# A change to a kernel

A Trainium2 kernel in raw Bass. Each change is traced through the code before it is run; then its result is given, and at the end why.

## The inputs

From the reference program:

~~~python
kernel_name = 'mk_xattn_ffn_d1_seqx_r8_068f8f'
~~~

The reference program's inputs, by name, type and shape:

~~~text
x: float32 [8, 128, 512]
ctx_4096: float32 [8, 128, 512]
L0_xattn_Wq: float32 [512, 4096]
L0_xattn_Wk: float32 [512, 512]
L0_xattn_Wv: float32 [512, 512]
L0_xattn_Wo: float32 [4096, 512]
L0_ffn_w_gate: float32 [1376, 512]
L0_ffn_w_up: float32 [1376, 512]
L0_ffn_w_down: float32 [512, 1376]
~~~

## The kernel

This version passes the check below. Parts that the changes do not touch are left out, as marked.

~~~python
from contextlib import ExitStack
import concourse.bass as bass
from concourse import mybir
F32 = mybir.dt.float32
F16 = mybir.dt.float16
I32 = mybir.dt.int32
ALU = mybir.AluOpType
ACT = mybir.ActivationFunctionType
AX = mybir.AxisListType
P = 128
B, T, H = 8, 128, 512
TOK = B * T
HC = H // P
NG, GH, D = 4, 8, 128
FF = 1376
FT = -(-FF // P)
BLK = 32
QUADS = 16
UNITS = 3 * FT
X_SCALE = 2.0 ** 6
W_SCALE = 2.0 ** 10
QKV_SCALE = 2.0 ** 6
P_SCALE = 2.0 ** 12
PROJ_OUT = QKV_SCALE / (X_SCALE * W_SCALE)
HEAD_OUT = QKV_SCALE / (P_SCALE * QKV_SCALE)
WO_OUT = 1.0 / (QKV_SCALE * W_SCALE)
SCORE = float(D) ** -0.5 / QKV_SCALE ** 2
QMAX = 65535.0
ROUND1 = 1.5 * 2.0 ** 23
SIG_STEPS = 65536.0
WMAX = 7.0
KB = 256
LATE = 12
P_ACT = range(5, 10)
OQ_AT = (0, 5, FT)
X2_AT = {12: (0, 1), 13: (2, 3), 14: (4, 5), 15: (6,)}
def last(g):
    return isinstance(g, int) and g == NG - 1
def build(nc, x, ctx_t, wq, wk, wv, wo, w_units, w_ready, out):
    stack = ExitStack()
    with stack:
        arena = stack.enter_context(nc.sbuf_tensor("arena", [P, 204 * KB], F32))
        def f32(kb, n):
            return arena[:, kb * KB:kb * KB + n]
        def f16(kb, n):
            return arena[:, kb * KB:kb * KB + n // 2].bitcast(F16)
        def small(name, shape, dt=F32):
            return stack.enter_context(nc.sbuf_tensor(name, shape, dt))
        def sem(name):
            return stack.enter_context(nc.semaphore(name))
# ... lines 51 to 53 left out
        wq_s = f16(96, 8192).rearrange("p (r c n) -> p r c n", r=2, c=HC)
        wo_s = f16(112, 16384).rearrange("p (b r h n) -> p b r h n", b=2, r=2, h=GH)
        q_s = f16(144, 8192).rearrange("p (b r h t) -> p b r h t", b=2, r=2, h=GH)
        p_s = f32(160, 1024).rearrange("p (h t) -> p h t", h=4)
        pt_s = f16(164, 2048).rearrange("p (r c t) -> p r c t", r=2, c=2)
        o_s = f16(168, 1024).rearrange("p (r t) -> p r t", r=2)
        wq_raw = f32(170, 1024).rearrange("p (s c n) -> p s c n", s=2, c=HC)
        wo_raw = f32(174, 1024).rearrange("p (s n) -> p s n", s=2)
# ... lines 62 to 66 left out
        xln = f32(144, 4096).rearrange("p (b h) -> p b h", b=B)
        wkv_raw = f32(96, 4096).rearrange("p (m c n) -> p m c n", m=2, c=HC)
        wkv_s = f16(128, 8192).rearrange("p (m r c n) -> p m r c n", m=2, r=2, c=HC)
        wgu = f16(0, 2 * FT * 1024).rearrange("p (u r n) -> p u r n", u=2 * FT, r=2)
        xln2 = f32(48, 4096).rearrange("p (b h) -> p b h", b=B)
        x2t = f32(80, 4096).rearrange("p (c t) -> p c t", c=HC)
        xq = f16(44, 8192).rearrange("p (r c t) -> p r c t", r=2, c=HC)
        up = f32(60, FT * TOK).rearrange("p (t n) -> p t n", t=FT)
        gate = f32(104, FT * TOK).rearrange("p (t n) -> p t n", t=FT)
        oq = f16(104, 2 * FT * TOK).rearrange("p (r t n) -> p r t n", r=2, t=FT)
# ... lines 77 to 79 left out
        ident = small("ident", [P, P])
        warm = small("warm", [P, 512], F16)
        nraw = small("nraw", [P, 4])
        nmax = small("nmax", [P, 4])
        psums = small("psums", [P, 4])
        rsum = small("rsum", [P, 4])
        mhalf = small("mhalf", [P, B])
        bn = small("bn", [P, B, 6])
        mv = small("mv", [P, B, 2])
# ... lines 89 to 98 left out
        worst_all = small("worst_all", [P, 2, 2])
        qc = small("qc", [P, 5, 12])
        QX, QG, QU, QP, QO = range(5)
        banks = [stack.enter_context(nc.psum_tensor(f"bank{i}", [P, 512], F32)) for i in range(8)]
        SC, TR, OB, YB, QB, WB = 0, 2, 4, 5, 6, 7
        ctx_loaded = [sem(f"ctx_loaded{c}") for c in range(HC + 1)]
        wk_loaded = [sem(f"wk_loaded{c}") for c in range(HC)]
        wv_loaded, x_loaded = sem("wv_loaded"), sem("x_loaded")
# ... lines 107 to 109 left out
        wg_loaded, wu_loaded, wd_loaded = sem("wg_loaded"), sem("wu_loaded"), sem("wd_loaded")
# ... lines 111 to 118 left out
        wq_hi, wq_lo, wo_hi, wo_lo = sem("wq_hi"), sem("wq_lo"), sem("wo_hi"), sem("wo_lo")
        pool_passed, sp_passed, nraw_out = sem("pool_passed"), sem("sp_passed"), sem("nraw_out")
        sc_mm, max_out, exp_out, rsum_out, norm_out = (sem(n) for n in ("sc_mm", "max_out", "exp_out", "rsum_out", "norm_out"))
        tr_mm, pt_hi, tr_free = sem("tr_mm"), sem("pt_hi"), sem("tr_free")
        pv_mm, o_hi, o_lo = sem("pv_mm"), sem("o_hi"), sem("o_lo")
        wo_mm, y_add = sem("wo_mm"), sem("y_add")
        q_mm, q_hi, q_lo = sem("q_mm"), sem("q_hi"), sem("q_lo")
# ... lines 126 to 147 left out
        ready_d = w_ready.rearrange("u p n -> p u n")
        block = stack.enter_context(nc.Block())
        @block.sync
        def _(sp):
# ... lines 152 to 157 left out
            def load_wq(g, j):
                n = g * GH + j
                if not (isinstance(g, int) and g == 0 and j < 2):
                    sp.wait_ge(wq_lo, n - 1)
                    sp.sem_inc(sp_passed, 1)
                sp.dma_start(wq_raw[:, j % 2], wq_d[:, :, bass.ds(n * D, D)]).then_inc(wq_loaded[j % 2], 16)
# ... lines 164 to 173 left out
            def load_unit(g, k):
                sp.wait_ge(w_norm, g * FT + k + 1)
                sp.sem_inc(sp_passed, 1)
                sp.dma_start(f_raw, units_d[:, bass.ds(g * FT + k, 1), :].rearrange("p a n -> p (a n)")).then_inc(f_loaded, 16)
            def store_unit(g, k):
                sp.wait_ge(w_lo, g * FT + k + 2)
                sp.sem_inc(sp_passed, 1)
                sp.dma_start(ready_d[:, bass.ds(g * FT + k, 1), :].rearrange("p a n -> p (a n)"),
                             f_out[:, k % 2].rearrange("p r n -> p (r n)")).then_inc(w_stored[k % 2], 16)
            for s in w_stored:
                sp.sem_inc(s, 16)
            with sp.Fori(0, NG - 1) as g:
                load_unit(g, 0)
                for k in range(QUADS):
                    if k < GH:
                        load_wo(g + 1, k)
                    if k == 7:
                        load_wq(g + 1, 0)
                        load_wq(g + 1, 1)
                    if 9 <= k <= 11:
                        load_wq(g + 1, 2 * (k - 8))
                        load_wq(g + 1, 2 * (k - 8) + 1)
                    if 1 <= k <= FT:
                        store_unit(g, k - 1)
                    if k < FT - 1:
                        load_unit(g, k + 1)
            for j, s in enumerate(w_stored):
                sp.wait_ge(s, 16 + 16 * (NG - 1) * ((FT + 1 - j) // 2))
            sp.wait_ge(pv_mm, 2 * QUADS + 1)
            wgu_flat = wgu.rearrange("p u r n -> p u (r n)")
            sp.dma_start(wgu_flat[:, 0:FT], ready_d[:, 0:FT]).then_inc(wg_loaded, 16)
            sp.dma_start(wgu_flat[:, FT:2 * FT], ready_d[:, FT:2 * FT]).then_inc(wu_loaded, 16)
            sp.wait_ge(wo_mm, NG * QUADS + 1)
            sp.dma_start(wd_s.rearrange("p u r n -> p u (r n)"), ready_d[:, 2 * FT:UNITS]).then_inc(wd_loaded, 16)
            for b in range(B):
                sp.wait_ge(y_ready, b + 5)
                sp.dma_start(out_d[:, b, :], y[:, b, :]).then_inc(stored, 16)
            sp.wait_ge(stored, 16 * B)
        @block.tensor
        def _(pe):
# ... lines 214 to 269 left out
            def q_head(bank, h, pair, k):
                return three(banks[bank][:, (h % 2) * 256:(h % 2) * 256 + 256],
                             lambda r, c: wq_s[:, r, c, h * D:(h + 1) * D],
                             lambda r, c: src_t[:, 5, r, c, pair * 256:(pair + 1) * 256], HC)
            def scores(g, k, extra=0):
                t = g * QUADS + k
                if k % 4 < 2:
                    pe.wait_ge(q_lo, t + 2 + k % 4)
                b, hq, buf = k // 2, k % 2, (k // 4) % 2
                for j in range(2):
                    if not (isinstance(g, int) and g == 0 and k == 0):
                        pe.wait_ge(exp_out, 4 * t - 2 + 2 * j)
                    for hh in (2 * j, 2 * j + 1):
                        h = hq * 4 + hh
                        o = banks[SC + j][:, (hh % 2) * 256:(hh % 2) * 256 + 256].rearrange("p (u t) -> p u t", u=2)
                        for n, (i, r) in enumerate(((0, 0), (0, 1), (1, 0))):
                            mm = nc.tensor.matmul(o, q_s[:, buf, i, h, (b % 2) * P:(b % 2) * P + P],
                                                  kv5[:, g + 1, r, :, b * P:(b + 1) * P], start=n == 0, stop=n == 2)
                    mm.then_inc(sc_mm, 1)
            def transpose_p(g, k):
                t = g * QUADS + k
                pe.wait_ge(norm_out, t + 1)
                for c in range(2):
                    pe.wait_ge(tr_free, 2 * t + c + 1)
                    for hh in range(4):
                        mm = nc.tensor.transpose(banks[TR + c][:, hh * P:(hh + 1) * P], p_s[:, hh, c * P:(c + 1) * P], ident[:, :])
                    mm.then_inc(tr_mm, 1)
            def head_out(g, k):
                t, b = g * QUADS + k, k // 2
                for c in range(2):
                    pe.wait_ge(tr_free, 2 * t + c + 3)
                    for n, (i, r) in enumerate(((0, 0), (0, 1), (1, 0))):
                        mm = nc.tensor.matmul(banks[OB][:, :], kv[:, g + 1, 2 + i, (c * B + b) * P:(c * B + b + 1) * P],
                                              pt_s[:, r, c, :], start=c == 0 and n == 0, stop=c == 1 and n == 2)
                mm.then_inc(pv_mm, 1)
            def project(g, k):
                t, b, hq = g * QUADS + k, k // 2, k % 2
                if k == 0:
                    pe.wait_ge(wo_lo, g * GH + GH)
                if hq == 0:
                    pe.wait_ge(y_add, g * B + b + 1)
                par = g % 2
                pe.wait_ge(o_hi, t + 1)
                for hh in range(4):
                    for r in range(2):
                        nc.tensor.matmul(banks[YB][:, :], o_s[:, 0, hh * P:(hh + 1) * P], wo_s[:, par, r, hq * 4 + hh, :],
                                         start=hq == 0 and hh == 0 and r == 0, stop=False)
                pe.wait_ge(o_lo, t + 1)
                for hh in range(4):
                    mm = nc.tensor.matmul(banks[YB][:, :], o_s[:, 1, hh * P:(hh + 1) * P], wo_s[:, par, 0, hq * 4 + hh, :],
                                          start=False, stop=hq == 1 and hh == 3)
                mm.then_inc(wo_mm, 1)
# ... lines 322 to 328 left out
            def transpose_x2(b):
                pe.wait_ge(ln2_out, b + 1)
                if b >= 2:
                    pe.wait_ge(x2_copied, b - 1)
                for c in range(HC):
                    mm = nc.tensor.transpose(banks[QB + b % 2][:, c * P:(c + 1) * P], xln2[:, b, c * P:(c + 1) * P], ident[:, :])
                mm.then_inc(x2_mm, 1)
            def step(g, k):
                t = g * QUADS + k
                scores(*((g, k + 1) if k < QUADS - 1 else (g + 1, 0)))
                transpose_p(g, k)
                if not last(g) and 1 <= k <= FT:
                    transpose_w(g, k - 1)
                pair = (k // 4 + 1) % 4
                if k >= 12:
                    pe.wait_ge(wq_lo, g * GH + GH + 2 * (k % 4) + 2)
                pe.wait_ge(q_lo, t + 4)
                q_head(QB, 2 * (k % 4), pair, k)
                head_out(g, k)
                q_head(QB, 2 * (k % 4) + 1, pair, k).then_inc(q_mm, 1)
                project(g, k)
            def late_step(k):
                if k < QUADS - 1:
                    scores(NG - 1, k + 1)
                transpose_p(NG - 1, k)
                for b in X2_AT[k]:
                    transpose_x2(b)
                if k > LATE:
                    project(NG - 1, k - 1)
                head_out(NG - 1, k)
            for f in range(4):
                if f == 3:
                    pe.wait_ge(kv_free, 36)
                    scores(0, 0)
                pe.wait_ge(wq_lo, 2 * f + 2)
                if f == 0:
                    pe.wait_ge(xt_free, 12)
                if f >= 2:
                    pe.wait_ge(q_lo, f - 1)
                q_head(QB + f % 2, 2 * f, 0, 0)
                q_head(QB + f % 2, 2 * f + 1, 0, 0).then_inc(q_mm, 1)
            with pe.Fori(0, NG - 1) as g:
                for k in range(QUADS):
                    step(g, k)
# ... lines 373 to 380 left out
            def ffn_part(m, th, t, c):
                for n, (i, j) in enumerate(((0, 0), (0, 1), (1, 0))):
                    mm = nc.tensor.matmul(banks[t % 4][:, :], wgu[:, m * FT + t, i, c * P:(c + 1) * P],
                                          xq[:, j, c, bass.ds(th * 512, 512)],
                                          start=c == 0 and n == 0, stop=c == HC - 1 and n == 2)
                return mm
            def ffn_tiles(m, th, first, mm_sem, free_sem):
                for t in range(first, FT):
                    pe.wait_ge(free_sem, th * FT + t + 1)
                    for c in range(HC):
                        mm = ffn_part(m, th, t, c)
                    mm.then_inc(mm_sem, 1)
            pe.wait_ge(wg_loaded, 16)
            for c in range(HC):
                pe.wait_ge(xq_lo, c + 1)
                for t in range(3):
# ... lines 397 to 404 left out
            for c in range(HC):
                pe.wait_ge(xq_lo, HC + c + 1)
                mm = ffn_part(0, 1, 0, c)
            mm.then_inc(g_mm, 1)
            ffn_tiles(0, 1, 1, g_mm, g_free)
            pe.wait_ge(wu_loaded, 16)
            for t in range(4):
                pe.wait_ge(g_free, 2 * FT + min(t, 2) + 1)
                for c in range(HC):
# ... lines 414 to 433 left out
        def _(act):
            def hi(dst, src, scale):
                return nc.scalar.activation(dst, src, ACT.Copy, scale=scale)
# ... lines 437 to 445 left out
            def wo_part(g, j):
                act.wait_ge(wo_loaded[j % 2], g * (16 * GH // 2) + 16 * (j // 2 + 1))
                hi(wo_s[:, g % 2, 0, j, :], wo_raw[:, j % 2], W_SCALE).then_inc(wo_hi, 1)
# ... lines 449 to 471 left out
            with act.Fori(0, 2) as i:
                for j in range(4):
                    v_hi(i * 4 + 24 + j + 1, i * 512 + (B + j) * P, j)
                    act.wait_ge(wo_loaded[j % 2], i * 32 + 16 * (j // 2 + 1))
                    hi(wo_s[:, 0, 0, bass.ds(i * 4 + j, 1), :].rearrange("p a n -> p (a n)"), wo_raw[:, j % 2], W_SCALE).then_inc(wo_hi, 1)
            def q_part(f, buf, head, bank):
                act.wait_ge(q_mm, f + 1)
                hi(q_s[:, buf, 0, head:head + 2, :], banks[bank][:, :].rearrange("p (h t) -> p h t", h=2), PROJ_OUT).then_inc(q_hi, 1)
            def exps(t):
                act.wait_ge(tr_mm, 2 * t)
                for hh in range(4):
                    act.wait_ge(max_out, 2 * t + hh // 2 + 1)
                    nc.scalar.activation(p_s[:, hh, :], banks[SC + hh // 2][:, (hh % 2) * 256:(hh % 2) * 256 + 256], ACT.Exp,
                                             bias=nmax[:, hh:hh + 1], scale=SCORE, accum_out=psums[:, hh:hh + 1]).then_inc(exp_out, 1)
            def unit_hi(g, k):
                v = g * FT + k
                act.wait_ge(w_mm, v + 2)
                act.wait_ge(w_stored[k % 2], (g * ((FT + 1 - k % 2) // 2) + k // 2 + 1) * 16)
                hi(f_out[:, k % 2, 0], banks[WB][:, :], W_SCALE).then_inc(w_hi, 1)
            def step(g, k):
                t = g * QUADS + k
                final, late = last(g), last(g) and k >= LATE
                for c in range(2):
                    act.wait_ge(tr_mm, 2 * t + c + 1)
                    hi(pt_s[:, 0, c, :], banks[TR + c][:, :], 1.0).then_inc(pt_hi, 1)
                if not (final and k == QUADS - 1):
                    exps(t + 1)
                if late:
                    for b in X2_AT[k]:
                        copy_x2(b)
                if not final and 1 <= k <= FT:
                    unit_hi(g, k - 1)
                act.wait_ge(pv_mm, t + 1)
                act.wait_ge(wo_mm, t + 1)
                hi(o_s[:, 0, :], banks[OB][:, :], HEAD_OUT).then_inc(o_hi, 1)
                if not late:
                    q_part(t + 4, (k // 4 + 1) % 2, 2 * (k % 4), QB)
                if not final and 1 <= k <= GH:
                    wo_part(g + 1, k - 1)
            def copy_x2(b):
                act.wait_ge(x2_mm, b + 1)
                nc.scalar.activation(x2t[:, :, b * P:(b + 1) * P], banks[QB + b % 2][:, :].rearrange("p (c t) -> p c t", c=HC),
                                     ACT.Copy, scale=1.0).then_inc(x2_copied, 1)
            for f in range(4):
                if f == 3:
                    exps(0)
                q_part(f, 0, 2 * f, QB + f % 2)
            with act.Fori(0, NG - 1) as g:
                for k in range(QUADS):
                    step(g, k)
# ... lines 522 to 584 left out
        def _(dve):
            def lo(dst, src, part, scale):
                return nc.vector.scalar_tensor_tensor(out=dst, in0=src, scalar=scale, in1=part, op0=ALU.mult, op1=ALU.subtract)
# ... lines 588 to 591 left out
                dve.wait_ge(dve_chain, chained[0])
            dve.sem_inc(kv_free, 4)
            dve.sem_inc(xt_free, 4)
            dve.sem_inc(tr_free, 2)
            dve.sem_inc(y_add, 1)
            dve.sem_inc(w_lo, 1)
            dve.sem_inc(g_free, 3)
# ... lines 599 to 652 left out
            def q_part(f, buf, head, bank):
                dve.wait_ge(q_hi, f + 1)
                lo(q_s[:, buf, 1, head:head + 2, :], banks[bank][:, :].rearrange("p (h t) -> p h t", h=2),
                   q_s[:, buf, 0, head:head + 2, :], PROJ_OUT).then_inc(q_lo, 1)
            def maxima(t):
                for j in range(2):
                    dve.wait_ge(sc_mm, 2 * t + j + 1)
                    nc.vector.tensor_reduce(nraw[:, 2 * j:2 * j + 2], banks[SC + j][:, :].rearrange("p (h t) -> p h t", h=2),
                                            AX.X, ALU.max, negate=True).then_inc(nraw_out, 1)
                for j in range(2):
                    dve.wait_ge(nraw_out, 2 * t + j + 1)
                    nc.vector.tensor_scalar(nmax[:, 2 * j:2 * j + 2], nraw[:, 2 * j:2 * j + 2], SCORE, None, ALU.mult).then_inc(max_out, 1)
            def reciprocals(t):
                dve.wait_ge(exp_out, 4 * t + 4)
                nc.vector.reciprocal(rsum[:, :], psums[:, :]).then_inc(rsum_out, 1)
            def unit_scales(g, k):
                v, s = g * FT + k, k % 2
                dve.wait_ge(f_loaded, (v + 1) * 16)
                dve.wait_ge(w_dq, v + 1 if k == 0 else v)
                nc.vector.tensor_reduce(amax[:, s, :], f_raw.rearrange("p (n k) -> p n k", k=BLK), AX.X, ALU.max,
                                        apply_absolute_value=True).then_inc(amax_out, 1)
                dve.wait_ge(amax_out, v + 1)
                nc.vector.tensor_scalar(wscale[:, s, :], amax[:, s, :], 1.0 / WMAX, 1e-12, ALU.mult, ALU.max).then_inc(wscale_fl, 1)
                dve.wait_ge(wscale_fl, v + 1)
                nc.vector.reciprocal(winv[:, s, :], wscale[:, s, :]).then_inc(wscale_out, 1)
# ... lines 678 to 683 left out
            def unit_lo(g, k):
                dve.wait_ge(w_hi, g * FT + k + 1)
                lo(f_out[:, k % 2, 1], banks[WB][:, :], f_out[:, k % 2, 0], W_SCALE).then_inc(w_lo, 1)
# ... lines 687 to 689 left out
            def ln2_stats(b):
                dve.wait_ge(y_add, (NG - 1) * B + b + 2)
                nc.vector.bn_stats(bn[:, b, :], y[:, b, :]).then_inc(ln2_stat, 1)
                dve.wait_ge(ln2_stat, b + 1)
                nc.vector.bn_aggr(mv[:, b, :], bn[:, b, :]).then_inc(ln2_mv, 1)
                dve.wait_ge(ln2_mv, b + 1)
                nc.vector.tensor_scalar(veps[:, b:b + 1], mv[:, b, 1:2], 1e-5, None, ALU.add).then_inc(ln2_var, 1)
                if b == B - 1:
                    y_extremes(b)
            def ln2_apply(b):
                dve.wait_ge(ln2_rstd, b + 1)
                nc.vector.tensor_scalar(xln2[:, b, :], y[:, b, :], mv[:, b, 0:1], rstd[:, b:b + 1], ALU.subtract, ALU.mult).then_inc(ln2_out, 1)
                if b < B - 1:
                    y_extremes(b)
                dve.wait_ge(y_ext_out, b + 1)
                nc.vector.tensor_scalar(stats[:, QX, :, b], y_ext[:, b, :], mv[:, b, 0:1], rstd[:, b:b + 1],
                                        ALU.subtract, ALU.mult).then_inc(x2_stat, 1)
            def add_y(b, t):
                dve.wait_ge(wo_mm, t + 2)
                nc.vector.scalar_tensor_tensor(out=y[:, b, :], in0=banks[YB][:, :], scalar=WO_OUT, in1=y[:, b, :],
                                               op0=ALU.mult, op1=ALU.add).then_inc(y_add, 1)
            def step(g, k):
                t = g * QUADS + k
                final, late = last(g), last(g) and k >= LATE
                if not (final and k == QUADS - 1):
                    maxima(t + 1)
                for c in range(2):
                    dve.wait_ge(pt_hi, 2 * t + c + 1)
                    lo(pt_s[:, 1, c, :], banks[TR + c][:, :], pt_s[:, 0, c, :], 1.0).then_inc(tr_free, 1)
                if not final and k < FT:
                    unit_scales(g, k)
                if not (final and k == QUADS - 1):
                    reciprocals(t + 1)
                if not final and 1 <= k <= FT:
                    unit_lo(g, k - 1)
                if late and k > LATE and k % 2 == 0:
                    add_y(k // 2 - 1, t - 1)
                if final and k >= 2 and k % 2 == 0:
                    ln2_stats(k // 2 - 1)
                dve.wait_ge(o_hi, t + 1)
                lo(o_s[:, 1, :], banks[OB][:, :], o_s[:, 0, :], HEAD_OUT).then_inc(o_lo, 1)
                if not final and k < FT:
                    unit_round(g, k)
                if not late:
                    q_part(t + 4, (k // 4 + 1) % 2, 2 * (k % 4), QB)
                if not final:
                    if 1 <= k <= GH:
                        j = k - 1
                        dve.wait_ge(wo_hi, g * GH + GH + j + 1)
                        par = (g + 1) % 2
                        lo(wo_s[:, par, 1, j, :], wo_raw[:, j % 2], wo_s[:, par, 0, j, :], W_SCALE).then_inc(wo_lo, 1)
                    if 9 <= k <= 12:
                        for j in (2 * (k - 9), 2 * (k - 9) + 1):
                            dve.wait_ge(wq_hi, g * GH + GH + j + 1)
                            lo(wq_s[:, 1, :, j * D:(j + 1) * D], wq_raw[:, j % 2], wq_s[:, 0, :, j * D:(j + 1) * D],
                               W_SCALE).then_inc(wq_lo, 1)
                if final and k >= 2 and k % 2 == 0:
                    ln2_apply(k // 2 - 1)
                if k % 2 and not late:
                    add_y(k // 2, t)
            for f in range(4):
                if f == 3:
                    maxima(0)
                    reciprocals(0)
                q_part(f, 0, 2 * f, QB + f % 2)
            with dve.Fori(0, NG - 1) as g:
                for k in range(QUADS):
                    step(g, k)
            for k in range(QUADS):
                step(NG - 1, k)
            add_y(B - 1, NG * QUADS - 1)
            ln2_stats(B - 1)
            ln2_apply(B - 1)
            def quantisers(number, tensors):
# ... lines 764 to 898 left out
        def _(pool):
# ... lines 900 to 902 left out
            nc.gpsimd.affine_select(out=ident[:, :], in_=ident[:, :], compare_op=ALU.not_equal, fill=1.0, base=0,
                                    pattern=[[-1, P]], channel_multiplier=1).then_inc(ident_set, 1)
            pool.wait_ge(mhalf_set, 1)
            pool.wait_ge(ln_var, 1)
            nc.gpsimd.tensor_tensor(rstd[:, :], veps[:, :], mhalf[:, :], ALU.pow).then_inc(ln_rstd, 1)
            def normalise(t):
                pool.wait_ge(rsum_out, t + 1)
                pool.sem_inc(pool_passed, 1)
                for hh in range(4):
                    last = nc.gpsimd.tensor_scalar(p_s[:, hh, :], p_s[:, hh, :], rsum[:, hh:hh + 1], P_SCALE, ALU.mult, ALU.mult)
                last.then_inc(norm_out, 1)
            def blocks(ap):
                return ap.rearrange("p (n k) -> p n k", k=BLK)
            def spread(scales):
                return scales.unsqueeze(2).to_broadcast([P, H // BLK, BLK])
            def unit_normalise(g, k):
                v, s = g * FT + k, k % 2
                pool.wait_ge(wscale_out, v + 1)
                pool.wait_ge(w_mm, v + 1 if k == 0 else v)
                nc.gpsimd.tensor_tensor(blocks(f_w[:, s, :]), blocks(f_raw), spread(winv[:, s, :]), ALU.mult).then_inc(w_norm, 1)
            def unit_dequantise(g, k):
                v, w = g * FT + k, blocks(f_w[:, k % 2, :])
                pool.wait_ge(w_round, v + 1)
                nc.gpsimd.tensor_tensor(w, w, spread(wscale[:, k % 2, :]), ALU.mult).then_inc(w_dq, 1)
            def ln2_root(b):
                pool.wait_ge(ln2_var, b + 1)
                nc.gpsimd.tensor_tensor(rstd[:, b:b + 1], veps[:, b:b + 1], mhalf[:, b:b + 1], ALU.pow).then_inc(ln2_rstd, 1)
            def step(g, k):
                t, final = g * QUADS + k, last(g)
                if not final and 9 <= k <= 12:
                    pool.wait_ge(q_mm, t + 4)
                    for j in (2 * (k - 9), 2 * (k - 9) + 1):
                        pool.wait_ge(wq_loaded[j % 2], g * (16 * GH // 2) + 16 * GH // 2 + 16 * (j // 2 + 1))
                        pool.sem_inc(pool_passed, 1)
                        nc.gpsimd.tensor_scalar(wq_s[:, 0, :, j * D:(j + 1) * D], wq_raw[:, j % 2], W_SCALE, 1.0,
                                                ALU.mult, ALU.mult).then_inc(wq_hi, 1)
                if not final and k < FT:
                    unit_normalise(g, k)
                if not (final and k == QUADS - 1):
                    normalise(t + 1)
                if not final and k < FT:
                    unit_dequantise(g, k)
                if final and k >= 2 and k % 2 == 0:
                    ln2_root(k // 2 - 1)
            pool.sem_inc(w_norm, 1)
            pool.sem_inc(w_dq, 1)
            normalise(0)
            with pool.Fori(0, NG - 1) as g:
                for k in range(QUADS):
                    step(g, k)
# ... lines 953 to 971 left out
def kernel(**inputs):
# ... lines 973 to 994 left out
    for name, a in laid_out.items():
        arrays[f"in_{name}"] = _np.ascontiguousarray(a)
        args.append(nc.dram_tensor(f"in_{name}", a.shape, _mybir.dt.from_np(a.dtype), kind="ExternalInput").ap())
    args.append(nc.dram_tensor("w_ready", (UNITS, P, 2 * H), F16, kind="Internal").ap())
    args.append(nc.dram_tensor("out_0", (B, T, H), F32, kind="ExternalOutput").ap())
# ... lines 1000 to 1003 left out
~~~

## The check

Each version is built for the chip and then run in the instruction-level simulator with its race detector on. The run must end, and the outputs must be finite and agree with the reference within bounds. A version can fail by a data race, a semaphore race, a deadlock, NaN or inf, wrong values, a read of memory that it has not written, or a refusal by the build. The simulator fills memory that was never written with NaN and refuses most reads of bytes that still belong to an earlier tile. The race detector takes semaphore waits and drains, with what follows from them, as order. Queue order serves between TensorE's matmuls and transposes, except in the row-tile case below; on another engine it does not order a compute instruction's write after an earlier compute instruction's read, whatever the distance. It also counts as data races, when nothing orders them, two engines on one PSUM bank and 32-partition quadrant, reads included; two matmuls from different row tiles of one tiling mode into one bank and quadrant; and two Pool instructions in which different Q7 cores both read or both write the same 16 partitions, the cores being counted from each operand's start partition. A wait on an engine's compute instruction covers its earlier compute instructions. Most reads of SBUF or PSUM bytes last written under another tensor's name are refused, padding included.

## Change 1, to the kernel above

~~~diff
--- before.py
+++ after.py
@@ -30,7 +30,9 @@
 SIG_STEPS = 65536.0
 WMAX = 7.0
 KB = 256
-LATE = 12
+AHEAD = 2
+Q_AHEAD = 6
+LATE = QUADS - Q_AHEAD
 P_ACT = range(5, 10)
 OQ_AT = (0, 5, FT)
 X2_AT = {12: (0, 1), 13: (2, 3), 14: (4, 5), 15: (6,)}
@@ -54,8 +56,9 @@
         wq_s = f16(96, 8192).rearrange("p (r c n) -> p r c n", r=2, c=HC)
         wo_s = f16(112, 16384).rearrange("p (b r h n) -> p b r h n", b=2, r=2, h=GH)
         q_s = f16(144, 8192).rearrange("p (b r h t) -> p b r h t", b=2, r=2, h=GH)
-        p_s = f32(160, 1024).rearrange("p (h t) -> p h t", h=4)
-        pt_s = f16(164, 2048).rearrange("p (r c t) -> p r c t", r=2, c=2)
+        p_s = f32(160, 2048).rearrange("p (b c h t) -> p b c h t", b=2, c=2, h=4)
+        p_16 = f16(0, 4096).rearrange("p (b r n) -> p b r n", b=2, r=2)
+        pt_s = f16(8, 4096).rearrange("p (b r c t) -> p b r c t", b=2, r=2, c=2)
         o_s = f16(168, 1024).rearrange("p (r t) -> p r t", r=2)
         wq_raw = f32(170, 1024).rearrange("p (s c n) -> p s c n", s=2, c=HC)
         wo_raw = f32(174, 1024).rearrange("p (s n) -> p s n", s=2)
@@ -67,10 +70,10 @@
         xln = f32(144, 4096).rearrange("p (b h) -> p b h", b=B)
         wkv_raw = f32(96, 4096).rearrange("p (m c n) -> p m c n", m=2, c=HC)
         wkv_s = f16(128, 8192).rearrange("p (m r c n) -> p m r c n", m=2, r=2, c=HC)
-        wgu = f16(0, 2 * FT * 1024).rearrange("p (u r n) -> p u r n", u=2 * FT, r=2)
-        xln2 = f32(48, 4096).rearrange("p (b h) -> p b h", b=B)
+        wgu = f16(16, 2 * FT * 1024).rearrange("p (u r n) -> p u r n", u=2 * FT, r=2)
+        xln2 = f32(112, 4096).rearrange("p (b h) -> p b h", b=B)
         x2t = f32(80, 4096).rearrange("p (c t) -> p c t", c=HC)
-        xq = f16(44, 8192).rearrange("p (r c t) -> p r c t", r=2, c=HC)
+        xq = f16(0, 8192).rearrange("p (r c t) -> p r c t", r=2, c=HC)
         up = f32(60, FT * TOK).rearrange("p (t n) -> p t n", t=FT)
         gate = f32(104, FT * TOK).rearrange("p (t n) -> p t n", t=FT)
         oq = f16(104, 2 * FT * TOK).rearrange("p (r t n) -> p r t n", r=2, t=FT)
@@ -81,8 +84,8 @@
         warm = small("warm", [P, 512], F16)
         nraw = small("nraw", [P, 4])
         nmax = small("nmax", [P, 4])
-        psums = small("psums", [P, 4])
-        rsum = small("rsum", [P, 4])
+        psums = small("psums", [P, 2, 4])
+        rsum = small("rsum", [P, 2, 4])
         mhalf = small("mhalf", [P, B])
         bn = small("bn", [P, B, 6])
         mv = small("mv", [P, B, 2])
@@ -99,8 +102,9 @@
         worst_all = small("worst_all", [P, 2, 2])
         qc = small("qc", [P, 5, 12])
         QX, QG, QU, QP, QO = range(5)
-        banks = [stack.enter_context(nc.psum_tensor(f"bank{i}", [P, 512], F32)) for i in range(8)]
-        SC, TR, OB, YB, QB, WB = 0, 2, 4, 5, 6, 7
+        psum = stack.enter_context(nc.psum_tensor("bank", [P, 8, 512], F32))
+        banks = [psum[:, i, :] for i in range(8)]
+        SC, OB, YB, QB, WB = 0, 4, 5, 6, 7
         ctx_loaded = [sem(f"ctx_loaded{c}") for c in range(HC + 1)]
         wk_loaded = [sem(f"wk_loaded{c}") for c in range(HC)]
         wv_loaded, x_loaded = sem("wv_loaded"), sem("x_loaded")
@@ -119,7 +123,7 @@
         wq_hi, wq_lo, wo_hi, wo_lo = sem("wq_hi"), sem("wq_lo"), sem("wo_hi"), sem("wo_lo")
         pool_passed, sp_passed, nraw_out = sem("pool_passed"), sem("sp_passed"), sem("nraw_out")
         sc_mm, max_out, exp_out, rsum_out, norm_out = (sem(n) for n in ("sc_mm", "max_out", "exp_out", "rsum_out", "norm_out"))
-        tr_mm, pt_hi, tr_free = sem("tr_mm"), sem("pt_hi"), sem("tr_free")
+        p_hi, p_lo, pt_loaded = sem("p_hi"), sem("p_lo"), [sem("pt_loaded0"), sem("pt_loaded1")]
         pv_mm, o_hi, o_lo = sem("pv_mm"), sem("o_hi"), sem("o_lo")
         wo_mm, y_add = sem("wo_mm"), sem("y_add")
         q_mm, q_hi, q_lo = sem("q_mm"), sem("q_hi"), sem("q_lo")
@@ -182,27 +186,38 @@
                              f_out[:, k % 2].rearrange("p r n -> p (r n)")).then_inc(w_stored[k % 2], 16)
             for s in w_stored:
                 sp.sem_inc(s, 16)
+            def turn_p(t, k):
+                sp.wait_ge(p_lo, t + 1)
+                sp.sem_inc(sp_passed, 1)
+                sp.dma_start_transpose(pt_s[:, k % 2].rearrange("p r c (h t) -> p (r c h) t", h=4),
+                                       p_16[:, k % 2].rearrange("p r n -> p (r n)")).then_inc(pt_loaded[k % 2], 16)
+            turn_p(0, 0)
             with sp.Fori(0, NG - 1) as g:
                 load_unit(g, 0)
                 for k in range(QUADS):
                     if k < GH:
                         load_wo(g + 1, k)
-                    if k == 7:
+                    if k == 5:
                         load_wq(g + 1, 0)
                         load_wq(g + 1, 1)
-                    if 9 <= k <= 11:
-                        load_wq(g + 1, 2 * (k - 8))
-                        load_wq(g + 1, 2 * (k - 8) + 1)
+                    if 7 <= k <= 9:
+                        load_wq(g + 1, 2 * (k - 6))
+                        load_wq(g + 1, 2 * (k - 6) + 1)
+                    turn_p(g * QUADS + k + 1, k + 1)
                     if 1 <= k <= FT:
                         store_unit(g, k - 1)
                     if k < FT - 1:
                         load_unit(g, k + 1)
             for j, s in enumerate(w_stored):
                 sp.wait_ge(s, 16 + 16 * (NG - 1) * ((FT + 1 - j) // 2))
-            sp.wait_ge(pv_mm, 2 * QUADS + 1)
             wgu_flat = wgu.rearrange("p u r n -> p u (r n)")
-            sp.dma_start(wgu_flat[:, 0:FT], ready_d[:, 0:FT]).then_inc(wg_loaded, 16)
-            sp.dma_start(wgu_flat[:, FT:2 * FT], ready_d[:, FT:2 * FT]).then_inc(wu_loaded, 16)
+            for k in range(QUADS - 1):
+                turn_p((NG - 1) * QUADS + k + 1, k + 1)
+                if k == 1:
+                    sp.wait_ge(pv_mm, (NG - 1) * QUADS)
+                if 1 <= k <= FT:
+                    sp.dma_start(wgu_flat[:, k - 1], ready_d[:, k - 1]).then_inc(wg_loaded, 16)
+                    sp.dma_start(wgu_flat[:, FT + k - 1], ready_d[:, FT + k - 1]).then_inc(wu_loaded, 16)
             sp.wait_ge(wo_mm, NG * QUADS + 1)
             sp.dma_start(wd_s.rearrange("p u r n -> p u (r n)"), ready_d[:, 2 * FT:UNITS]).then_inc(wd_loaded, 16)
             for b in range(B):
@@ -277,30 +292,22 @@
                     pe.wait_ge(q_lo, t + 2 + k % 4)
                 b, hq, buf = k // 2, k % 2, (k // 4) % 2
                 for j in range(2):
-                    if not (isinstance(g, int) and g == 0 and k == 0):
-                        pe.wait_ge(exp_out, 4 * t - 2 + 2 * j)
+                    if not (isinstance(g, int) and g == 0 and k < 2):
+                        pe.wait_ge(exp_out, 4 * t - 6 + 2 * j)
                     for hh in (2 * j, 2 * j + 1):
                         h = hq * 4 + hh
-                        o = banks[SC + j][:, (hh % 2) * 256:(hh % 2) * 256 + 256].rearrange("p (u t) -> p u t", u=2)
+                        o = banks[SC + 2 * (k % 2) + j][:, (hh % 2) * 256:(hh % 2) * 256 + 256].rearrange("p (u t) -> p u t", u=2)
                         for n, (i, r) in enumerate(((0, 0), (0, 1), (1, 0))):
                             mm = nc.tensor.matmul(o, q_s[:, buf, i, h, (b % 2) * P:(b % 2) * P + P],
                                                   kv5[:, g + 1, r, :, b * P:(b + 1) * P], start=n == 0, stop=n == 2)
-                    mm.then_inc(sc_mm, 1)
-            def transpose_p(g, k):
-                t = g * QUADS + k
-                pe.wait_ge(norm_out, t + 1)
+                mm.then_inc(sc_mm, 1)
+            def head_out(g, k):
+                b = k // 2
+                pe.wait_ge(pt_loaded[k % 2], 16 * (g * (QUADS // 2) + k // 2 + 1))
                 for c in range(2):
-                    pe.wait_ge(tr_free, 2 * t + c + 1)
-                    for hh in range(4):
-                        mm = nc.tensor.transpose(banks[TR + c][:, hh * P:(hh + 1) * P], p_s[:, hh, c * P:(c + 1) * P], ident[:, :])
-                    mm.then_inc(tr_mm, 1)
-            def head_out(g, k):
-                t, b = g * QUADS + k, k // 2
-                for c in range(2):
-                    pe.wait_ge(tr_free, 2 * t + c + 3)
                     for n, (i, r) in enumerate(((0, 0), (0, 1), (1, 0))):
                         mm = nc.tensor.matmul(banks[OB][:, :], kv[:, g + 1, 2 + i, (c * B + b) * P:(c * B + b + 1) * P],
-                                              pt_s[:, r, c, :], start=c == 0 and n == 0, stop=c == 1 and n == 2)
+                                              pt_s[:, k % 2, r, c, :], start=c == 0 and n == 0, stop=c == 1 and n == 2)
                 mm.then_inc(pv_mm, 1)
             def project(g, k):
                 t, b, hq = g * QUADS + k, k // 2, k % 2
@@ -334,39 +341,44 @@
                     mm = nc.tensor.transpose(banks[QB + b % 2][:, c * P:(c + 1) * P], xln2[:, b, c * P:(c + 1) * P], ident[:, :])
                 mm.then_inc(x2_mm, 1)
             def step(g, k):
-                t = g * QUADS + k
-                scores(*((g, k + 1) if k < QUADS - 1 else (g + 1, 0)))
-                transpose_p(g, k)
+                t, q = g * QUADS + k, k + Q_AHEAD
+                scores(*((g, k + AHEAD) if k < QUADS - AHEAD else (g + 1, k + AHEAD - QUADS)))
                 if not last(g) and 1 <= k <= FT:
                     transpose_w(g, k - 1)
-                pair = (k // 4 + 1) % 4
-                if k >= 12:
-                    pe.wait_ge(wq_lo, g * GH + GH + 2 * (k % 4) + 2)
-                pe.wait_ge(q_lo, t + 4)
-                q_head(QB, 2 * (k % 4), pair, k)
-                head_out(g, k)
-                q_head(QB, 2 * (k % 4) + 1, pair, k).then_inc(q_mm, 1)
-                project(g, k)
+                if k >= 1:
+                    project(g, k - 1)
+                if k >= LATE:
+                    pe.wait_ge(wq_lo, g * GH + GH + 2 * (k - LATE) + 2)
+                pe.wait_ge(q_lo, t + Q_AHEAD)
+                if k == QUADS - 1:
+                    head_out(g, k)
+                q_head(QB, 2 * (q % 4), (q // 4) % 4, k)
+                if k < QUADS - 1:
+                    head_out(g, k)
+                q_head(QB, 2 * (q % 4) + 1, (q // 4) % 4, k).then_inc(q_mm, 1)
+                if k == QUADS - 1:
+                    project(g, k)
             def late_step(k):
-                if k < QUADS - 1:
-                    scores(NG - 1, k + 1)
-                transpose_p(NG - 1, k)
-                for b in X2_AT[k]:
+                if k < QUADS - AHEAD:
+                    scores(NG - 1, k + AHEAD)
+                for b in X2_AT.get(k, ()):
                     transpose_x2(b)
-                if k > LATE:
-                    project(NG - 1, k - 1)
+                project(NG - 1, k - 1)
                 head_out(NG - 1, k)
-            for f in range(4):
+            for f in range(Q_AHEAD):
                 if f == 3:
                     pe.wait_ge(kv_free, 36)
                     scores(0, 0)
-                pe.wait_ge(wq_lo, 2 * f + 2)
+                if f == 5:
+                    scores(0, 1)
+                if f < 4:
+                    pe.wait_ge(wq_lo, 2 * f + 2)
                 if f == 0:
                     pe.wait_ge(xt_free, 12)
                 if f >= 2:
                     pe.wait_ge(q_lo, f - 1)
-                q_head(QB + f % 2, 2 * f, 0, 0)
-                q_head(QB + f % 2, 2 * f + 1, 0, 0).then_inc(q_mm, 1)
+                q_head(QB + f % 2, 2 * (f % 4), f // 4, 0)
+                q_head(QB + f % 2, 2 * (f % 4) + 1, f // 4, 0).then_inc(q_mm, 1)
             with pe.Fori(0, NG - 1) as g:
                 for k in range(QUADS):
                     step(g, k)
@@ -390,7 +402,7 @@
                     for c in range(HC):
                         mm = ffn_part(m, th, t, c)
                     mm.then_inc(mm_sem, 1)
-            pe.wait_ge(wg_loaded, 16)
+            pe.wait_ge(wg_loaded, 16 * FT)
             for c in range(HC):
                 pe.wait_ge(xq_lo, c + 1)
                 for t in range(3):
@@ -407,7 +419,7 @@
                 mm = ffn_part(0, 1, 0, c)
             mm.then_inc(g_mm, 1)
             ffn_tiles(0, 1, 1, g_mm, g_free)
-            pe.wait_ge(wu_loaded, 16)
+            pe.wait_ge(wu_loaded, 16 * FT)
             for t in range(4):
                 pe.wait_ge(g_free, 2 * FT + min(t, 2) + 1)
                 for c in range(HC):
@@ -477,12 +489,19 @@
             def q_part(f, buf, head, bank):
                 act.wait_ge(q_mm, f + 1)
                 hi(q_s[:, buf, 0, head:head + 2, :], banks[bank][:, :].rearrange("p (h t) -> p h t", h=2), PROJ_OUT).then_inc(q_hi, 1)
-            def exps(t):
-                act.wait_ge(tr_mm, 2 * t)
+            def exps(t, k, first=False):
+                if not first:
+                    act.wait_ge(p_lo, t - 1)
+                act.wait_ge(max_out, t + 1)
                 for hh in range(4):
-                    act.wait_ge(max_out, 2 * t + hh // 2 + 1)
-                    nc.scalar.activation(p_s[:, hh, :], banks[SC + hh // 2][:, (hh % 2) * 256:(hh % 2) * 256 + 256], ACT.Exp,
-                                             bias=nmax[:, hh:hh + 1], scale=SCORE, accum_out=psums[:, hh:hh + 1]).then_inc(exp_out, 1)
+                    bank = banks[SC + 2 * (k % 2) + hh // 2]
+                    nc.scalar.activation(p_s[:, k % 2, :, hh, :],
+                                         bank[:, (hh % 2) * 256:(hh % 2) * 256 + 256].rearrange("p (c t) -> p c t", c=2), ACT.Exp,
+                                         bias=nmax[:, hh:hh + 1], scale=SCORE,
+                                         accum_out=psums[:, k % 2, hh:hh + 1]).then_inc(exp_out, 1)
+            def p_upper(t, k):
+                act.wait_ge(norm_out, t + 1)
+                hi(p_16[:, k % 2, 0, :], p_s[:, k % 2].rearrange("p c h t -> p (c h t)"), 1.0).then_inc(p_hi, 1)
             def unit_hi(g, k):
                 v = g * FT + k
                 act.wait_ge(w_mm, v + 2)
@@ -490,32 +509,34 @@
                 hi(f_out[:, k % 2, 0], banks[WB][:, :], W_SCALE).then_inc(w_hi, 1)
             def step(g, k):
                 t = g * QUADS + k
-                final, late = last(g), last(g) and k >= LATE
-                for c in range(2):
-                    act.wait_ge(tr_mm, 2 * t + c + 1)
-                    hi(pt_s[:, 0, c, :], banks[TR + c][:, :], 1.0).then_inc(pt_hi, 1)
+                final, late, q = last(g), last(g) and k >= LATE, k + Q_AHEAD
                 if not (final and k == QUADS - 1):
-                    exps(t + 1)
-                if late:
-                    for b in X2_AT[k]:
-                        copy_x2(b)
+                    p_upper(t + 1, k + 1)
                 if not final and 1 <= k <= FT:
                     unit_hi(g, k - 1)
+                if not (final and k >= QUADS - AHEAD):
+                    exps(t + AHEAD, k + AHEAD)
+                if late:
+                    for b in X2_AT.get(k, ()):
+                        copy_x2(b)
+                if not final and 1 <= k <= GH:
+                    wo_part(g + 1, k - 1)
                 act.wait_ge(pv_mm, t + 1)
                 act.wait_ge(wo_mm, t + 1)
                 hi(o_s[:, 0, :], banks[OB][:, :], HEAD_OUT).then_inc(o_hi, 1)
                 if not late:
-                    q_part(t + 4, (k // 4 + 1) % 2, 2 * (k % 4), QB)
-                if not final and 1 <= k <= GH:
-                    wo_part(g + 1, k - 1)
+                    q_part(t + Q_AHEAD, (q // 4) % 2, 2 * (q % 4), QB)
             def copy_x2(b):
                 act.wait_ge(x2_mm, b + 1)
                 nc.scalar.activation(x2t[:, :, b * P:(b + 1) * P], banks[QB + b % 2][:, :].rearrange("p (c t) -> p c t", c=HC),
                                      ACT.Copy, scale=1.0).then_inc(x2_copied, 1)
-            for f in range(4):
+            for f in range(Q_AHEAD):
                 if f == 3:
-                    exps(0)
-                q_part(f, 0, 2 * f, QB + f % 2)
+                    exps(0, 0, first=True)
+                if f == 5:
+                    exps(1, 1, first=True)
+                    p_upper(0, 0)
+                q_part(f, f // 4, 2 * (f % 4), QB + f % 2)
             with act.Fori(0, NG - 1) as g:
                 for k in range(QUADS):
                     step(g, k)
@@ -592,7 +613,6 @@
                 dve.wait_ge(dve_chain, chained[0])
             dve.sem_inc(kv_free, 4)
             dve.sem_inc(xt_free, 4)
-            dve.sem_inc(tr_free, 2)
             dve.sem_inc(y_add, 1)
             dve.sem_inc(w_lo, 1)
             dve.sem_inc(g_free, 3)
@@ -654,17 +674,16 @@
                 dve.wait_ge(q_hi, f + 1)
                 lo(q_s[:, buf, 1, head:head + 2, :], banks[bank][:, :].rearrange("p (h t) -> p h t", h=2),
                    q_s[:, buf, 0, head:head + 2, :], PROJ_OUT).then_inc(q_lo, 1)
-            def maxima(t):
-                for j in range(2):
-                    dve.wait_ge(sc_mm, 2 * t + j + 1)
-                    nc.vector.tensor_reduce(nraw[:, 2 * j:2 * j + 2], banks[SC + j][:, :].rearrange("p (h t) -> p h t", h=2),
-                                            AX.X, ALU.max, negate=True).then_inc(nraw_out, 1)
-                for j in range(2):
-                    dve.wait_ge(nraw_out, 2 * t + j + 1)
-                    nc.vector.tensor_scalar(nmax[:, 2 * j:2 * j + 2], nraw[:, 2 * j:2 * j + 2], SCORE, None, ALU.mult).then_inc(max_out, 1)
-            def reciprocals(t):
+            def maxima(t, k):
+                dve.wait_ge(sc_mm, t + 1)
+                s = SC + 2 * (k % 2)
+                nc.vector.tensor_reduce(nraw[:, :], psum[:, s:s + 2, :].rearrange("p b (h t) -> p (b h) t", h=2),
+                                        AX.X, ALU.max, negate=True).then_inc(nraw_out, 1)
+                dve.wait_ge(nraw_out, t + 1)
+                nc.vector.tensor_scalar(nmax[:, :], nraw[:, :], SCORE, None, ALU.mult).then_inc(max_out, 1)
+            def reciprocals(t, k):
                 dve.wait_ge(exp_out, 4 * t + 4)
-                nc.vector.reciprocal(rsum[:, :], psums[:, :]).then_inc(rsum_out, 1)
+                nc.vector.reciprocal(rsum[:, k % 2, :], psums[:, k % 2, :]).then_inc(rsum_out, 1)
             def unit_scales(g, k):
                 v, s = g * FT + k, k % 2
                 dve.wait_ge(f_loaded, (v + 1) * 16)
@@ -710,20 +729,17 @@
                                                op0=ALU.mult, op1=ALU.add).then_inc(y_add, 1)
             def step(g, k):
                 t = g * QUADS + k
-                final, late = last(g), last(g) and k >= LATE
-                if not (final and k == QUADS - 1):
-                    maxima(t + 1)
-                for c in range(2):
-                    dve.wait_ge(pt_hi, 2 * t + c + 1)
-                    lo(pt_s[:, 1, c, :], banks[TR + c][:, :], pt_s[:, 0, c, :], 1.0).then_inc(tr_free, 1)
+                final, late, q = last(g), last(g) and k >= LATE, k + Q_AHEAD
+                if not final and 1 <= k <= FT:
+                    unit_lo(g, k - 1)
+                if not (final and k >= QUADS - AHEAD):
+                    maxima(t + AHEAD, k + AHEAD)
                 if not final and k < FT:
                     unit_scales(g, k)
-                if not (final and k == QUADS - 1):
-                    reciprocals(t + 1)
-                if not final and 1 <= k <= FT:
-                    unit_lo(g, k - 1)
-                if late and k > LATE and k % 2 == 0:
+                if k >= 2 and k % 2 == 0:
                     add_y(k // 2 - 1, t - 1)
+                if not (final and k >= QUADS - AHEAD):
+                    reciprocals(t + AHEAD, k + AHEAD)
                 if final and k >= 2 and k % 2 == 0:
                     ln2_stats(k // 2 - 1)
                 dve.wait_ge(o_hi, t + 1)
@@ -731,33 +747,35 @@
                 if not final and k < FT:
                     unit_round(g, k)
                 if not late:
-                    q_part(t + 4, (k // 4 + 1) % 2, 2 * (k % 4), QB)
+                    q_part(t + Q_AHEAD, (q // 4) % 2, 2 * (q % 4), QB)
                 if not final:
                     if 1 <= k <= GH:
                         j = k - 1
                         dve.wait_ge(wo_hi, g * GH + GH + j + 1)
                         par = (g + 1) % 2
                         lo(wo_s[:, par, 1, j, :], wo_raw[:, j % 2], wo_s[:, par, 0, j, :], W_SCALE).then_inc(wo_lo, 1)
-                    if 9 <= k <= 12:
-                        for j in (2 * (k - 9), 2 * (k - 9) + 1):
+                    if 7 <= k <= 10:
+                        for j in (2 * (k - 7), 2 * (k - 7) + 1):
                             dve.wait_ge(wq_hi, g * GH + GH + j + 1)
                             lo(wq_s[:, 1, :, j * D:(j + 1) * D], wq_raw[:, j % 2], wq_s[:, 0, :, j * D:(j + 1) * D],
                                W_SCALE).then_inc(wq_lo, 1)
                 if final and k >= 2 and k % 2 == 0:
                     ln2_apply(k // 2 - 1)
-                if k % 2 and not late:
+                if k == QUADS - 1:
                     add_y(k // 2, t)
-            for f in range(4):
+            for f in range(Q_AHEAD):
                 if f == 3:
-                    maxima(0)
-                    reciprocals(0)
-                q_part(f, 0, 2 * f, QB + f % 2)
+                    maxima(0, 0)
+                    reciprocals(0, 0)
+                if f == 5:
+                    maxima(1, 1)
+                    reciprocals(1, 1)
+                q_part(f, f // 4, 2 * (f % 4), QB + f % 2)
             with dve.Fori(0, NG - 1) as g:
                 for k in range(QUADS):
                     step(g, k)
             for k in range(QUADS):
                 step(NG - 1, k)
-            add_y(B - 1, NG * QUADS - 1)
             ln2_stats(B - 1)
             ln2_apply(B - 1)
             def quantisers(number, tensors):
@@ -905,12 +923,17 @@
             pool.wait_ge(mhalf_set, 1)
             pool.wait_ge(ln_var, 1)
             nc.gpsimd.tensor_tensor(rstd[:, :], veps[:, :], mhalf[:, :], ALU.pow).then_inc(ln_rstd, 1)
-            def normalise(t):
+            def normalise(t, k):
                 pool.wait_ge(rsum_out, t + 1)
                 pool.sem_inc(pool_passed, 1)
                 for hh in range(4):
-                    last = nc.gpsimd.tensor_scalar(p_s[:, hh, :], p_s[:, hh, :], rsum[:, hh:hh + 1], P_SCALE, ALU.mult, ALU.mult)
-                last.then_inc(norm_out, 1)
+                    done = nc.gpsimd.tensor_scalar(p_s[:, k % 2, :, hh, :], p_s[:, k % 2, :, hh, :], rsum[:, k % 2, hh:hh + 1], P_SCALE,
+                                                   ALU.mult, ALU.mult)
+                done.then_inc(norm_out, 1)
+            def p_lower(t, k):
+                pool.wait_ge(p_hi, t + 1)
+                nc.gpsimd.tensor_tensor(p_16[:, k % 2, 1, :], p_s[:, k % 2].rearrange("p c h t -> p (c h t)"), p_16[:, k % 2, 0, :],
+                                        ALU.subtract).then_inc(p_lo, 1)
             def blocks(ap):
                 return ap.rearrange("p (n k) -> p n k", k=BLK)
             def spread(scales):
@@ -929,24 +952,28 @@
                 nc.gpsimd.tensor_tensor(rstd[:, b:b + 1], veps[:, b:b + 1], mhalf[:, b:b + 1], ALU.pow).then_inc(ln2_rstd, 1)
             def step(g, k):
                 t, final = g * QUADS + k, last(g)
-                if not final and 9 <= k <= 12:
-                    pool.wait_ge(q_mm, t + 4)
-                    for j in (2 * (k - 9), 2 * (k - 9) + 1):
+                if not (final and k == QUADS - 1):
+                    p_lower(t + 1, k + 1)
+                if not final and 7 <= k <= 10:
+                    pool.wait_ge(q_mm, t + Q_AHEAD)
+                    for j in (2 * (k - 7), 2 * (k - 7) + 1):
                         pool.wait_ge(wq_loaded[j % 2], g * (16 * GH // 2) + 16 * GH // 2 + 16 * (j // 2 + 1))
                         pool.sem_inc(pool_passed, 1)
                         nc.gpsimd.tensor_scalar(wq_s[:, 0, :, j * D:(j + 1) * D], wq_raw[:, j % 2], W_SCALE, 1.0,
                                                 ALU.mult, ALU.mult).then_inc(wq_hi, 1)
                 if not final and k < FT:
                     unit_normalise(g, k)
-                if not (final and k == QUADS - 1):
-                    normalise(t + 1)
+                if not (final and k >= QUADS - AHEAD):
+                    normalise(t + AHEAD, k + AHEAD)
                 if not final and k < FT:
                     unit_dequantise(g, k)
                 if final and k >= 2 and k % 2 == 0:
                     ln2_root(k // 2 - 1)
             pool.sem_inc(w_norm, 1)
             pool.sem_inc(w_dq, 1)
-            normalise(0)
+            normalise(0, 0)
+            normalise(1, 1)
+            p_lower(0, 0)
             with pool.Fori(0, NG - 1) as g:
                 for k in range(QUADS):
                     step(g, k)
~~~

### Trace

1. The hunks in order.
 - Constants: `AHEAD = 2`, `Q_AHEAD = 6`, `LATE = 10`.
 - Arena: `p_s` doubles (160..168 KiB), new `p_16` at 0..8, `pt_s` moves to 8..16, `wgu` to 16..60, `xln2` to 112..128, `xq` to 0..16.
 - `psums` and `rsum` gain two slots.
 - PSUM becomes one tensor with `banks` as views; score banks are 0,1 and 2,3.
 - Semaphores: `tr_mm`, `pt_hi`, `tr_free` go; `p_hi`, `p_lo`, `pt_loaded[2]` come.
 - SP: `turn_p` (DMA transpose), earlier `load_wq`, weight loads split into 11 pairs.
 - PE: scores two ahead, projections of q six ahead, `transpose_p` removed, `project` one step late, new `wq_lo` waits, `16 * FT` waits.
 - ACT: `exps` two ahead, `p_upper`. DVE: merged `maxima`, reordered step, `wq` lows at k 7..10. Pool: `p_lower`, `wq` highs at k 7..10.

2. Arena. Are the moved buffers free? From `kv[:, g + 1, 2 + i, ...]`, each slot is four times 2048 fp16, or 16 KiB, so groups 0..2 occupy 16..64, given a base at 0 (the defining lines are left out). `wgu` covers 16..60 and its first load follows `sp.wait_ge(pv_mm, (NG - 1) * QUADS)`, 48, when `head_out(47)` is complete; scores of those groups come earlier on PE. `xln2` lies over `wo_s` parity 0, last read by `project(2, 15)`; group 3 uses parity 1, and `ln2_apply(0)` follows a group 3 `y_add`. Both hold.

3. `p_16` and `pt_s` reuse. Could `p_upper(t+1)` overwrite slot (t+1)%2 while `turn_p` of t-1 still reads it? ACT passed `act.wait_ge(pv_mm, t + 1)` in step t-1, with value t, so `head_out(t-1)` had ended, and that waited for its `pt_loaded`. `p_lower` waits on `p_hi`, and `turn_p` on `p_lo`, so the `pt_s` rewrite inherits the same order. For t = 5, slot 0 was read by `head_out(4)`, and ACT saw `pv_mm` 5 before `p_upper(6)`. Ordered.

4. Transpose legality and layout. Operands are fp16, 128 partitions, an SBUF destination, issued from SP, which satisfies the Trainium skill's DMA page: two-byte dtype, partitions a multiple of 16, HWDGE only. All transposes come from one issuing stream, so the cross-stream corruption warning does not apply. Input columns are (r, c, h, t), 16 blocks of 128; output blocks are (r c h), so `pt_s[:, k % 2, r, c, :]` holds (h, query), as `head_out` wants. Full counts are awaited: t = 0 gives 16, t = 16 (g=1, k=0) gives 16*(8+1) = 144, the ninth even transfer. Correct.

5. Scores and softmax slots. Scores t into its bank pair need `exps(t-2)`: `4 * t - 6 + 2 * j` is 4(t-2)+2+2j, the two heads of each bank. For t = 2: 2 then 4. Does `maxima(t+2)` overwrite the single `nmax` while `exps(t+1)` reads it? DVE ran `reciprocals(t+1)` in the previous step, waiting for `exp_out` 4(t+1)+4, so those reads are over. `psums` and `p_s` slots are guarded by `act.wait_ge(p_lo, t - 1)`. The two-bank reduction is allowed; the skill's advanced-details page permits one instruction to read several PSUM banks.

6. Prologue. PE issues q0, q1, q2, scores 0, q3, q4, scores 1 (wait `q_lo` 4), q5. ACT: q0..q2, `exps(0)`, q3, q4, `exps(1)`, `p_upper(0)`, q5. DVE follows the same pattern. Pool: `normalise(0)`, `normalise(1)`, `p_lower(0)`. `p_upper(0)` needs `norm_out` 1, supplied by Pool from `rsum_out` 1; `p_lower(0)` needs `p_hi` 1 after `rsum_out` 2. No cycle appears, and q parts 4 and 5 go to the other `q_s` buffer.

7. `wq_s` rewrite. Pool at k = 7 waits `q_mm` 13 for g = 0, so parts 0..12 are complete; part 12 is the last use of heads 0,1. At k = 10 it waits 16, and parts 13..15 are then done. SP at k = 7 waits `wq_lo` 9 and 10 for its loads, produced at the end of DVE step 7, which does not need the later `turn_p(8)`. This gives eight `wq_lo` increments per loop group, at k = 7, 8, 9, 10, two each.

8. The PE waits on that count:
 `if k >= LATE: pe.wait_ge(wq_lo, g * GH + GH + 2 * (k - LATE) + 2)`.
 Are all these values reachable? Before the loop, eight heads are filled: the prologue waits 2, 4, 6, 8, and `load_wq` uses `wq_lo, n - 1`, with n = 8 needing 7. So the count is 8 on entry and 16 after DVE step (0,10).
 With g = 0 the waits are: k=10: 10; k=11: 12; k=12: 14; k=13: 16; k=14: 18; k=15: 20. The old code ran only k = 12..15 and peaked at 16. Now six steps use the formula, and parts 20 and 21 belong to heads 0..3 again, so the last two ask for increments that group 0 never makes.

9. Could something else supply 17 and 18 before step (0,14) finishes? The next `wq_lo` increments are in DVE step (1,7), because `if 7 <= k <= 10` is the only printed loop producer. They need `wq_hi` from Pool step (1,7), after `pool.wait_ge(q_mm, t + Q_AHEAD)`, 16+7+6 = 29. PE stopped at (0,14) has produced 6+14 = 20 `q_mm` increments. DVE itself stops at (0,14) on `dve.wait_ge(o_hi, t + 1)`: ACT's `o_hi` needs `pv_mm` 15, and `head_out(0, 14)` stands after the blocked wait. The part of the prologue that fills `wq_lo` is left out; its count is fixed by the printed eight-head waits and by `load_wq`, whose guard on raw slots would be unsound with extra increments. The cycle is closed.

10. Remaining places, briefly. `project(k-1)` waits for `o_lo` before `head_out(k)` rewrites OB; at k = 15 `project` runs in the same step, so k = 0 is covered. `add_y(k // 2 - 1, t - 1)` needs `wo_mm` t+1, which `project(k-1)` gives before `head_out(k)`. `q_s` reuse: ACT step t writes part t+6 after scores t+2, past the last reader two pairs earlier. `wg_loaded` and `wu_loaded` are awaited at 16*11. These are sound.

11. Forecast. The new SBUF and PSUM accesses traced are ordered and the transpose operands look legal, so no earlier failure stands out. What decides is the `wq_lo` wait at k = 14 of the first group: it asks for 18 where 16 is the most obtainable, and the later producers depend on PE getting past it. That occurs on every schedule, and the kernel should hang there.

Verdict before the run: it deadlocks (chance of passing: 3 in 100).

### Result

The version deadlocked.

~~~text
DeadlockException: Deadlock detected!
simulate(): machine quiescent with 7 timeline(s) still parked — deadlock:
  Core 0: DVE waits for ACT, ACT waits for PE, PE waits for DVE.
  The program has branches, so an instruction said to be still to come may never run.
  Core 0: DVE is stuck at I-7475 (TensorScalarPtr, kernel.py:608): o_hi (Sem159) is 14 and must be >= 15. ACT I-5610 (Activation, kernel.py:448) adds 1 on each pass of its loop, and ACT is stuck in that loop at I-6010; 31 more instructions would add to it.
  Core 0: ACT is stuck at I-6010 (EventSemaphore, just before kernel.py:448): pv_mm (Sem158) is 14 and must be >= 15. PE I-1544 (Matmult, kernel.py:309) adds 1 on each pass of its loop, and PE is stuck in that loop at I-2966; 31 more instructions would add to it.
  Core 0: PE is stuck at I-2966 (RegisterAlu, just before kernel.py:233): wq_lo (Sem143) is 16 and must be >= 18. DVE I-7276 (TensorScalarPtr, kernel.py:608) adds 1 on each pass of its loop, and DVE is stuck in that loop at I-7475; 7 more instructions would add to it.
  Core 0: SP is stuck at I-505 (EventSemaphore, just before kernel.py:192): p_lo (Sem155) is 16 and must be >= 17. PL I-8264 (TensorTensor, kernel.py:935) adds 1 on each pass of its loop, and PL is stuck in that loop at I-8531; 30 more instructions would add to it.
  Core 0: PL is stuck at I-8531 (TensorTensor, kernel.py:935): p_hi (Sem154) is 16 and must be >= 17. ACT I-5597 (Activation, kernel.py:448) adds 1 on each pass of its loop, and ACT is stuck in that loop at I-6010; 30 more instructions would add to it.
~~~

## Trying a fix

Steps 8 and 9 found this fault. PE at I-2966 wants `wq_lo` 18 and has 16: 0 * 8 + 8 + 2 * (14 - 10) + 2. Eight heads make four pairs, so the wait belongs to k = 10..13 only; k = 14 and 15 reuse pairs already awaited.

~~~diff
--- before.py
+++ after.py
@@ -348,5 +348,5 @@
                 if k >= 1:
                     project(g, k - 1)
-                if k >= LATE:
+                if LATE <= k < LATE + 4:
                     pe.wait_ge(wq_lo, g * GH + GH + 2 * (k - LATE) + 2)
                 pe.wait_ge(q_lo, t + Q_AHEAD)
~~~

The remaining waits ask for 10, 12, 14 and 16 in group 0, all made by DVE steps 7 to 10. Parts 20 and 21 read heads 0..3, which the waits at k = 10 and 11 cover, so no order is lost. Steps 14 and 15, the loop boundary, the final group and the values have not yet been run; a second fault may sit there, chiefly in the moved buffers against left-out lines. Chance of passing: 82 in 100.

The patched version passed the check.

The run confirms that the `wq_lo` wait was the fault, and that no second one hides behind it under this check; the patched version was not run on a chip. The patch cures the fault: the waits that guard a first use at k = 10 to 13 stay, and the two that could not be met before PE passed them are gone. It gives up no overlap and no part of the change, and no other printed place needs the same mend.

## Why change 1 failed

A wait may ask only for increments that its producer can make without the waiter getting past it. The rule comes from the code's semaphore counts. Before the change `if k >= 12` left exactly four steps to the end of the group, one for each pair of heads, so the open upper end did no harm. A chip would hang too (not run): the Trainium skill's page on debugging hangs lists unsatisfiable semaphore waits as a cause.

The trace in hindsight. The forecast was right. Steps 8 and 9 decided it, and both hold on recount.

Step 2 rests on the left-out base of `kv`, and step 9 on the left-out prologue that fills `wq_lo`. The message settles the second, since the count stands at 16. The patched version, which differs from the failing one only in this condition, shows that the moved buffers and transposes satisfy the check; for the chip they remain not run.

To carry over. When a change alters the steps at which a wait runs or the count it asks for, as the earlier start at `LATE` does here, evaluate the wait's formula over all those steps, the last one included, and compare it with the increments the producer can make before the waiter must proceed.
